# A change to a kernel

A Trainium2 kernel in raw Bass. Each change is traced through the code before it is run; then its result is given, and at the end why.

## The inputs

From the reference program:

~~~python
kernel_name = 'mk_gnn_resnorm_d4_gnn_r32_58aa83'
~~~

The reference program's inputs, by name, type and shape:

~~~text
x: float32 [3125, 128]
src: int32 [100000]
dst: int32 [100000]
edge_attr_9: float32 [100000, 9]
edge_weight: float32 [100000]
L0_gnn_gate_W: float32 [128, 128]
L0_gnn_gate_b: float32 [128]
L0_gnn_W1: float32 [128, 128]
L0_gnn_b1: float32 [128]
L0_gnn_W2: float32 [128, 128]
L0_gnn_b2: float32 [128]
L1_gnn_W: float32 [128, 128]
L1_gnn_b: float32 [128]
L2_gnn_W0: float32 [128, 256]
L2_gnn_b0: float32 [256]
L2_gnn_W1: float32 [256, 256]
L2_gnn_b1: float32 [256]
L2_gnn_W2: float32 [256, 256]
L2_gnn_b2: float32 [256]
L2_gnn_W3: float32 [256, 128]
L2_gnn_b3: float32 [128]
L3_gnn_w0: float32 [32, 1, 32]
L3_gnn_w1: float32 [32, 1, 32]
L3_gnn_w2: float32 [32, 1, 32]
L3_gnn_w3: float32 [32, 1, 32]
L3_gnn_w4: float32 [32, 1, 32]
~~~

## The kernel

This version passes the check below. Parts that the changes do not touch are left out, as marked.

~~~python
from contextlib import ExitStack
import concourse.bass as bass
from concourse import mybir
F32 = mybir.dt.float32
BF16 = mybir.dt.bfloat16
F16 = mybir.dt.float16
I32 = mybir.dt.int32
U32 = mybir.dt.uint32
ALU = mybir.AluOpType
ACT = mybir.ActivationFunctionType
AX = mybir.AxisListType
RMAX = bass.bass_isa.ReduceOp.max
RADD = bass.bass_isa.ReduceOp.add
P = 128
D = 128
N = 3125
E = 100000
NB = -(-N // P)
LAST = N - (NB - 1) * P
CW = 512
NCH = -(-N // CW)
GT = 4
NG = -(-E // (P * GT))
NT = NG * GT
WIN = 22
SW = N + WIN + 1
NLOOP = NB
FAR = 8192
# ... lines 29 to 34 stand in the diff
ROWW = NPARTS * D
NEIGHBORS = 10.0
class Counter:
    def __init__(self, sem):
        self.sem, self.value = sem, 0
class Engine:
    def __init__(self):
        self.steps = []
    def wait(self, *tokens):
        for token in tokens:
            if token is not None:
                self.steps.append(lambda e, t=token: e.wait_ge(t[0], t[1]))
    def run(self, fn, counter=None, by=1):
        if counter is None:
            self.steps.append(fn)
            return None
        counter.value += by
        self.steps.append(lambda e: fn(e).then_inc(counter.sem, by))
        return (counter.sem, counter.value)
    def chain(self, counter, *fns):
        token = None
        for fn in fns:
            self.wait(token)
            token = self.run(fn, counter)
        return token
    def emit(self, engine):
        self.flag = None
        for step in self.steps:
            step(engine)
def chunk_shape(c):
    if (c + 1) * CW <= N:
        return CW // P, P, CW
    assert N - c * CW == LAST
    return 1, LAST, LAST
def build_program(nc, a):
    with ExitStack() as ctx:
        def sb(name, shape, dt):
            return ctx.enter_context(nc.sbuf_tensor(name, shape, dt))
        def counter(name):
            return Counter(ctx.enter_context(nc.semaphore(name)))
        pe, dve, act, pool, sp = Engine(), Engine(), Engine(), Engine(), Engine()
# ... lines 76 to 81 stand in the diff
        U = sb("U", [P, NB * 2 * ROWW // 2], F32)
        agg_sb = sb("agg_sb", [P, 2, CW], F32)
        val = sb("val", [P, CW // P, D], F32)
        xres = sb("xres", [P, CW // P, D], F32)
        parts = sb("parts", [P, CW // P, NPARTS, D], BF16)
        w_sb = sb("w_sb", [P, 2, 2 * D], F32)
# ... lines 88 to 97 stand in the diff
        bias_col = sb("bias_col", [P, 2], F32)
        deg_sb = sb("deg_sb", [P, NB], F32)
        def carve(region, at, shape, dt):
            size = 1
            for s in shape:
                size *= s
            words = -(-size * (2 if dt in (BF16, F16) else 4) // 4)
            view = region[:, at:at + words]
            if dt != F32:
                view = view.bitcast(dt)
            view = view[:, 0:size]
            if len(shape) == 2:
                view = view.rearrange("p (a b) -> p a b", a=shape[0])
            if len(shape) == 3:
                view = view.rearrange("p (a b c) -> p a b c", a=shape[0], b=shape[1])
            return view, at + words
        at = 0
        src_i, at = carve(U, at, [NT], I32)
        dst_i, at = carve(U, at, [NT], I32)
        code_f, at = carve(U, at, [NT], F32)
        lo_f, at = carve(U, at, [NT], F32)
        off_f, at = carve(U, at, [NT], F32)
        code_iota, at = carve(U, at, [CODES], F16)
        lo_iota, at = carve(U, at, [P], F16)
        base_f, at = carve(U, at, [NG], F32)
        group_min, at = carve(U, at, [NG], F32)
        ident, at = carve(U, at, [P], BF16)
        code_hot, at = carve(U, at, [2 * GT, CODES], BF16)
        lo_hot, at = carve(U, at, [2, GT, P], BF16)
        window, at = carve(U, at, [2, CODES], BF16)
        assert at <= U.shape[1], at
# ... lines 129 to 135 stand in the diff
        e_off, at = carve(U, at, [NT], F32)
        win_iota, at = carve(U, at, [WIN], F32)
        hot, at = carve(U, at, [2, GT, WIN], F32)
        hot_w, at = carve(U, at, [2, GT, WIN], F32)
        k_at = U.shape[1] - NJ * D
        assert at <= k_at, at
        S_words = S[:, :, :].rearrange("p h d -> p (h d)").bitcast(F32)
        at = 0
        acc_j, at = carve(S_words, at, [NJ, SW], F32)
        attr, at = carve(S_words, at, [NT, NJ], F32)
        coef0, at = carve(S_words, at, [GT * NJ, WIN], F32)
        coef1, at = carve(S_words, at, [GT * NJ, WIN], F32)
        coef = [coef0, coef1]
# ... lines 149 to 155 stand in the diff
        g_iota, at = carve(U, at, [CW], F32)
        g_hot, at = carve(U, at, [CW], F32)
        g_zero, at = carve(U, at, [CW], BF16)
        g_rows, at = carve(U, at, [2 * ROWW], BF16)
        g_idx, at = carve(U, at, [1], U32)
        assert at <= k_at, at
        pa = ctx.enter_context(nc.psum_tensor("pa", [P, 4, 512], F32))
        pw = ctx.enter_context(nc.psum_tensor("pw", [P, 2, 512], F32))
        pd = ctx.enter_context(nc.psum_tensor("pd", [P, 512], F32))
        s_edges = counter("s_edges")
        s_const = counter("s_const")
        s_zero = counter("s_zero")
        s_prep = counter("s_prep")
        s_pred = counter("s_pred")
        s_code = counter("s_code")
        s_lo = counter("s_lo")
        s_win = counter("s_win")
        s_wcopy = counter("s_wcopy")
        s_wadd = counter("s_wadd")
        s_deg = counter("s_deg")
        s_sqrt = counter("s_sqrt")
# ... lines 177 to 182 stand in the diff
        s_w = counter("s_w")
        s_b = counter("s_b")
        s_agg = counter("s_agg")
        s_aggc = counter("s_aggc")
        s_out = counter("s_out")
        s_v = counter("s_v")
        s_a = counter("s_a")
        s_xl = counter("s_xl")
        s_xs = counter("s_xs")
# ... lines 192 to 194 left out
        s_lane = counter("s_lane")
# ... lines 196 to 201 left out
        s_accd = counter("s_accd")
# ... lines 203 to 209 left out
        s_g_done = counter("s_g_done")
        t_dst = sp.run(lambda e: e.dma_start(dst_i, a["dst"][:, 0:NT]), s_edges, 16)
        t_src = act.run(lambda e: e.dma_start(src_i, a["src"][:, 0:NT]), s_esrc, 16)
        def clear(engine, lo, hi):
            return engine.run(lambda e: e.memset(S[:, lo:hi, :].rearrange("p h d -> p (h d)").bitcast(F32), 0.0),
                              s_zero)
        pool.run(lambda e: e.iota(code_iota, pattern=[[1, CODES]], base=0, channel_multiplier=0,
                                  allow_small_or_imprecise_dtypes=True), s_const)
        pool.run(lambda e: e.iota(lo_iota, pattern=[[1, P]], base=0, channel_multiplier=0,
# ... lines 219 to 224 stand in the diff
                                                     base=0, pattern=[[-1, P]], channel_multiplier=1), s_const)
        clear(pool, 0, 12)
        t_clear = clear(dve, 12, NB)
        dve.wait(t_dst)
        t = dve.run(lambda e: e.tensor_copy(off_f, dst_i), s_prep)
        dve.wait(t)
        t = dve.run(lambda e: e.tensor_reduce(group_min, off_f.rearrange("p (g t) -> p g t", t=GT), AX.X, ALU.min),
                    s_prep)
        dve.wait(t)
        t_gmin = dve.run(lambda e: e.tensor_scalar(group_min, group_min, -1.0, None, ALU.mult), s_prep)
        pool.wait(t_gmin)
        t_base = pool.run(lambda e: e.partition_all_reduce(base_f, group_min, P, RMAX), s_pred)
        dve.wait(t_src, t_gmin)
        t_hi = dve.run(lambda e: e.tensor_scalar(dst_i, src_i, 7, None, ALU.arith_shift_right), s_prep)
        dve.wait(t_hi)
        t_code = dve.run(lambda e: e.tensor_copy(code_f, dst_i), s_prep)
        t_lo = dve.run(lambda e: e.tensor_scalar(src_i, src_i, P - 1, None, ALU.bitwise_and), s_prep)
        dve.wait(t_lo)
        t_lof = dve.run(lambda e: e.tensor_copy(lo_f, src_i), s_prep)
        dve.wait(t_base)
# ... lines 245 to 250 stand in the diff
        beyond = lo_hot.rearrange("p a b c -> p (a b c)").bitcast(F32)[:, 0:NT // 2]
        for h in range(2):
            half = off_f[:, h * (NT // 2):(h + 1) * (NT // 2)]
            dve.wait((s_prep.sem, s_prep.value))
            dve.run(lambda e, half=half: e.tensor_scalar(beyond, half, float(WIN), float(FAR), ALU.is_ge, ALU.mult),
                    s_prep)
            dve.wait((s_prep.sem, s_prep.value))
            t_off = dve.run(lambda e, half=half: e.tensor_tensor(half, half, beyond, ALU.add), s_prep)
        dve.wait(t_off)
        t_codes = dve.run(lambda e: e.scalar_tensor_tensor(out=code_f, in0=code_f, scalar=float(WIN), in1=off_f,
# ... lines 261 to 266 stand in the diff
            t_diag = dve.run(lambda e, h=h, n=n: e.tensor_copy(S[0:n, h, h * P:h * P + n], ident[0:n, 0:n]), s_zero)
        def one_hots(g):
            if g >= 2:
                dve.wait((s_win.sem, g - 1))
            for t in range(GT):
                col = slice(GT * g + t, GT * g + t + 1)
                dve.run(lambda e, t=t, col=col: e.tensor_scalar(lo_hot[:, g % 2, t], lo_iota, lo_f[:, col], None,
                                                                ALU.is_equal), s_lo)
                dve.run(lambda e, t=t, col=col: e.tensor_scalar(code_hot[:, (g % 2) * GT + t], code_iota,
                                                                code_f[:, col], None, ALU.is_equal), s_code)
        def add_window(g):
            pool.wait((s_wcopy.sem, g + 1))
            if g:
                pool.wait((s_wadd.sem, g))
            def step(e):
                first = e.value_load(base_i[0:1, g:g + 1], min_val=0, max_val=N - 1)
                place = S[:, :, bass.ds(first, WIN)]
                return e.tensor_tensor(place, place, window[:, g % 2].rearrange("p (h w) -> p h w", w=WIN), ALU.add)
            pool.run(step, s_wadd)
        dve.wait(t_codes)
        pool.wait(t_basei, t_diag)
        for g in range(NG):
            b = g % 2
            one_hots(g)
            pe.wait((s_lo.sem, GT * (g + 1)), (s_code.sem, GT * (g + 1)))
            if g >= 2:
                pe.wait((s_wcopy.sem, g - 1))
            for t in range(GT):
                for bank, (h0, h1) in enumerate(((0, HB), (HB, NB))):
                    last = t == GT - 1 and bank == 1
                    pe.run(lambda e, b=b, t=t, bank=bank, h0=h0, h1=h1: e.matmul(
                        pa[:, 2 * b + bank, 0:(h1 - h0) * WIN], lo_hot[:, b, t],
                        code_hot[:, b * GT + t, h0 * WIN:h1 * WIN], start=(t == 0), stop=(t == GT - 1)),
                        s_win if last else None)
            act.wait((s_win.sem, g + 1))
            if g >= 2:
                act.wait((s_wadd.sem, g - 1))
            act.run(lambda e, b=b: e.activation(window[:, b, 0:HB * WIN], pa[:, 2 * b, 0:HB * WIN], ACT.Copy))
            act.run(lambda e, b=b: e.activation(window[:, b, HB * WIN:CODES], pa[:, 2 * b + 1, 0:CODES - HB * WIN],
# ... lines 306 to 311 stand in the diff
            for h in range(NB):
                k = P if h < NB - 1 else LAST
                last = d == NB - 1 and h == NB - 1
                pe.run(lambda e, d=d, m=m, h=h, k=k: e.matmul(pd[0:m, d:d + 1], S[0:k, h, d * P:d * P + m],
                                                              ones[0:k, :], start=(h == 0), stop=(h == NB - 1)),
                       s_deg if last else None)
        t_deg = (s_deg.sem, 1)
        dve.wait(t_codes)
        t = dve.run(lambda e: e.memset(deg_sb[:, :], 0.0), s_prep)
        dve.wait(t, t_deg)
        dve.run(lambda e: e.tensor_copy(deg_sb[:, 0:NB - 1], pd[:, 0:NB - 1]), s_prep)
        t = dve.run(lambda e: e.tensor_copy(deg_sb[0:LAST, NB - 1:NB], pd[0:LAST, NB - 1:NB]), s_prep)
        dve.wait(t)
        dve.run(lambda e: e.tensor_reduce(flag_f[:, 0:1], deg_sb[:, :], AX.X, ALU.max), s_prep)
        t = dve.run(lambda e: e.tensor_reduce(flag_f[:, 1:2], deg_sb[:, :], AX.X, ALU.add), s_prep)
        pool.wait(t)
        pool.run(lambda e: e.partition_all_reduce(flag_f[:, 2:3], flag_f[:, 0:1], P, RMAX), s_pred)
        t = pool.run(lambda e: e.partition_all_reduce(flag_f[:, 3:4], flag_f[:, 1:2], P, RADD), s_pred)
        dve.wait(t)
        dve.run(lambda e: e.tensor_scalar(flag_f[:, 4:5], flag_f[:, 2:3], float(EXACT), None, ALU.is_ge), s_prep)
# ... lines 332 to 338 stand in the diff
        def load_flag(engine):
            engine.wait(t_flag)
# ... lines 341 to 347 stand in the diff
                engine.guard = e.If(engine.general > 0) if general else e.If(engine.general < 1)
                engine.guard.__enter__()
            engine.run(step)
        def end(engine):
            def step(e):
                engine.guard.__exit__(None, None, None)
            engine.run(step)
        tiles_done = [0]
        general_bank = [None]
        def general_prepare(u_read):
            begin(sp, True)
# ... lines 359 to 370 left out
        def general_chunk(c, tiles, out, done, table=None, row_at=0, coef=None, ready=None):
            width = chunk_shape(c)[2]
            first = tiles_done[0]
# ... lines 374 to 381 left out
            t_prepared = (s_g_vec.sem, s_g_vec.value)
            t_before = (s_g_done.sem, s_g_done.value) if s_g_done.value else None
# ... lines 384 to 387 left out
            t_iota = pool.run(lambda e: e.iota(g_iota, pattern=[[1, CW]], base=c * CW, channel_multiplier=0,
                                               allow_small_or_imprecise_dtypes=True), s_g_pool)
            if table is not None:
                pool.wait(ready)
                def gather(e):
                    with e.Fori(0, tiles) as i:
                        e.wait_ge(s_g_col.sem, i * 2 + (2 * first + 1))
                        e.sem_inc(s_g_tick.sem, 1)
                        e.indirect_dma_start(row, None, table, bass.IndirectOffsetOnAxis(ap=g_idx, axis=0)) \
                            .then_inc(landed.sem, 16)
# ... lines 398 to 402 left out
            def one_hots(e):
                with e.Fori(0, tiles) as i:
                    e.wait_ge(s_g_mm.sem, i + (first + 1))
                    e.tensor_copy(g_idx, g_src[:, bass.ds(i, 1)]).then_inc(s_g_col.sem, 1)
                    if f32:
                        ins = e.tensor_scalar(hot, g_iota[:, 0:width], g_dst[:, bass.ds(i, 1)],
                                              coef(i), ALU.is_equal, ALU.mult)
                    else:
                        ins = e.tensor_scalar(hot, g_iota[:, 0:width], g_dst[:, bass.ds(i, 1)], None, ALU.is_equal)
                    ins.then_inc(s_g_col.sem, 1)
            begin(dve, True)
            dve.wait(t_prepared, t_iota)
            dve.run(one_hots)
            end(dve)
            def products(e):
                if first == 0:
                    e.sem_inc(s_g_mm.sem, 1)
                e.matmul(out, g_zero[:, 0:P], g_zero[:, 0:width], start=True, stop=False, skip_group_check=True)
                with e.Fori(0, tiles) as i:
                    e.wait_ge(s_g_col.sem, i * 2 + (2 * first + 2))
                    if table is not None:
                        e.wait_ge(landed.sem, i * 16 + (rows_first + 16))
                    if f32:
                        ins = e.matmul(out, row, hot, start=False, stop=False, skip_group_check=True)
                    elif table is None:
                        ins = e.matmul(out, g_rows[:, 0:P], hot, start=False, stop=False, skip_group_check=True)
                    else:
                        for part in range(NPARTS):
                            at = row_at + part * D
                            ins = e.matmul(out, row[:, at:at + D], hot, start=False, stop=False,
                                           skip_group_check=True)
                    ins.then_inc(s_g_mm.sem, 1)
                ins = e.matmul(out, g_zero[:, 0:P], g_zero[:, 0:width], start=False, stop=True,
                               skip_group_check=True)
                ins.then_inc(s_g_done.sem, 1)
                if done is not None:
                    e.wait_ge(s_g_done.sem, t_done[1])
                    e.sem_inc(done.sem, 1)
            s_g_done.value += 1
            t_done = (s_g_done.sem, s_g_done.value)
            begin(pe, True)
            pe.wait(t_iota, general_bank[0])
# ... lines 445 to 448 left out
        for c in range(NCH):
            nq, m, width = chunk_shape(c)
# ... lines 451 to 475 left out
        t_dinv = dve.run(lambda e: e.reciprocal(dinv[:, :], dinv[:, :]), s_prep)
        sp.wait(t_dinv)
        t_dinv_tab = sp.run(lambda e: e.dma_start(dinv_tab.rearrange("(h p) -> p h", p=P), dinv[:, :],
                                                        allow_slow_non_contiguous=True), s_dt, 16)
        def wait_v(value=None):
            return (s_v.sem, s_v.value)
        state = {
            "unit": 0,
            "out_read": [None, None],
            "agg_free": [None] * 4,
            "agg_sb_read": None,
            "w_read": None,
# ... lines 488 to 493 stand in the diff
        }
        def load_weights(src, nin, nout, bias):
            sp.wait(state["w_read"])
            w = sp.run(lambda e: e.dma_start(w_sb[:, 0:nin, 0:nout * D], src), s_w, 16)
            sp.wait(state["bias_read"])
            b = None
            if bias is not None:
                b = sp.run(lambda e: e.dma_start(bias_sb[:, 0:nout * D], bias), s_b, 16)
            return w, b
        def load_residual(table, c):
# ... lines 504 to 510 left out
        def split_and_store(c, buf, table, half):
            nq, r, n = chunk_shape(c)
            v = buf[0:r, 0:nq, :]
            part = [parts[0:r, 0:nq, i, :] for i in range(NPARTS)]
# ... lines 515 to 550 left out
        def product(c, lhs_of, rhs_of, nin, t_w, wait_for):
# ... lines 552 to 554 left out
            pe.wait(t_w, wait_for, state["out_read"][bank])
            for q in range(nq):
                for i in range(nin):
                    last = q == nq - 1 and i == nin - 1
# ... lines 559 to 563 left out
        def dstep(fn, *tokens):
            dve.wait(wait_v() if s_v.value else None, *tokens)
# ... lines 566 to 578 left out
            state["out_read"][bank] = dstep(lambda e: e.tensor_tensor(v, out, dv, ALU.mult), t_out,
                                            state["val_stored"])
# ... lines 581 to 592 left out
        def load_parts(table, nhalf):
# ... lines 594 to 598 left out
            for i in range(5):
                full = per if i < 4 else per - 1
                h0 = i * per
# ... lines 602 to 610 left out
        def convolution(table_in, nin, nout, weights, bias, table_out=None, relu=False, x_in=None, x_out=None,
                        next_weights=None):
            fused = next_weights is not None
            t_w, t_b = load_weights(weights, nin, nout, next_weights if fused else bias)
            t_bc = None
            if fused:
                sp.wait(state["bias_col_read"])
                t_bc = sp.run(lambda e: e.dma_start(bias_col[:, :], bias), s_bc, 16)
                next_w = bias_sb[:, :].rearrange("p (i d) -> p i d", d=D)
            general_prepare(state["u_read"])
            view, t_parts, per = load_parts(table_in, nin)
            t_table = state["parts_stored"]
            t_x = [load_residual(x_in, 0) if x_in is not None else None]
            def aggregate(c, i):
                width = chunk_shape(c)[2]
                bank = 2 * (c % 2) + i
                pe.wait(state["agg_free"][bank])
                begin(pe, False)
                for h in range(NB):
# ... lines 630 to 635 stand in the diff
                        t = pe.run(lambda e, h=h, k=k, at=at, first=first, last=last: e.matmul(
                            pa[:, bank, 0:width], view[0:k, h, at:at + D], S[0:k, h, c * CW:c * CW + width],
                            start=first, stop=last), s_agg if last else None)
                end(pe)
                general_bank[0] = None
                general_chunk(c, NT + NLOOP, pa[:, bank, 0:width], s_agg, table_in, row_at=i * ROWW, ready=t_table)
                return t
            def copy_sums(c, i, t_sums):
                width, bank = chunk_shape(c)[2], 2 * (c % 2) + i
                act.wait(t_sums, state["agg_sb_read"])
                t = act.run(lambda e: e.activation(agg_sb[:, i, 0:width], pa[:, bank, 0:width], ACT.Copy), s_aggc)
                state["agg_free"][bank] = t
                return t
            def finish_fused(c, t_copied):
# ... lines 650 to 655 left out
                for o in range(2):
                    bank = state["unit"] % 2
                    state["unit"] += 1
                    pe.wait(t_w, t_copied, state["out_read"][bank])
# ... lines 660 to 665 left out
                for o, (bank, _) in enumerate(outs):
                    state["out_read"][bank] = dstep(lambda e, o=o, bank=bank: e.tensor_tensor(
                        agg_sb[:, o, 0:n], pw[:, bank, 0:n], flat[:, 0:n], ALU.mult), t, t_dr)
                    act.wait(state["out_read"][bank], t_bc)
# ... lines 670 to 679 left out
                state["out_read"][bank] = dstep(lambda e: e.tensor_tensor(v, out, dinv_of(c), ALU.mult), t_out,
                                                state["val_stored"])
# ... lines 682 to 705 left out
        def gate():
            t_w, t_b = load_weights(a["gate_w"], 1, 1, a["gate_b"])
            t_read = [None, None]
            def one_chunk(c):
# ... lines 710 to 714 left out
                bank, t_out = product(c, lambda i, q, r, c=c: agg_sb[:, c % 2, q * P:q * P + r],
                                      lambda i: w_sb[:, 0, 0:D], 1, t_w, t_xt)
                t_read[c % 2] = state["agg_sb_read"] = state["w_read"] = t_out
                v, x = views(c)
                out = out_view(c, bank)
                state["out_read"][bank] = state["bias_read"] = dstep(
                    lambda e, c=c: e.tensor_tensor(v, out, bias_of(c, 0), ALU.add), t_out, t_b)
                act.wait(wait_v())
                t = act.run(lambda e, v=v: e.activation(v, v, ACT.Sigmoid), s_a)
                state["x_read"] = dstep(lambda e, v=v, x=x: e.tensor_tensor(v, v, x, ALU.mult), t, t_x)
                dstep(lambda e, v=v, c=c: e.tensor_tensor(v, v, dinv_of(c), ALU.mult), t_dinv)
# ... lines 726 to 735 stand in the diff
            def coefficients(g):
                b = g % 2
                if g >= 2:
                    dve.wait((s_seg.sem, rows_read + g - 1))
                off = e_off[:, GT * g:GT * (g + 1)].unsqueeze(2).to_broadcast([P, GT, WIN])
                lane = win_iota.unsqueeze(1).to_broadcast([P, GT, WIN])
# ... lines 742 to 749 stand in the diff
                for t in range(GT):
# ... lines 751 to 783 stand in the diff
            sp.run(lambda e: e.dma_start(gather_idx, a["src"][:, 0:NT].bitcast(U32)), s_eload, 16)
            t = sp.run(lambda e: e.dma_start(e_off, offset_tab), s_eload, 16)
            end(sp)
            begin(pool, False)
            pool.wait(t_free)
            t_lane = pool.run(lambda e: e.iota(win_iota, pattern=[[1, WIN]], base=0, channel_multiplier=0,
                                               allow_small_or_imprecise_dtypes=True), s_lane)
            end(pool)
            return t, t_lane
        def weighted():
            t_table = state["val_stored"]
            t_free = state["u_read"]
            t_wt, t_b = load_weights(a["w_l1"], 1, 1, a["b_l1"])
            general_prepare(t_free)
            t_e, t_lane = load_edges(t_free)
            t_ew = sp.run(lambda e: e.dma_start(e_w, a["w"]), s_eload2, 16)
            dve.wait(t_free)
            t_acc = dve.run(lambda e: e.memset(acc, 0.0), s_accz)
            dve.wait(t_ew)
            begin(dve, False)
            dve.wait(t_lane)
            end(dve)
# ... lines 806 to 812 stand in the diff
                                  coef=lambda i: e_w[:, bass.ds(i, 1)], ready=t_table)
                begin(dve, True)
                dve.wait(t, t_acc)
                general_bank[0] = dve.run(lambda e, c=c, width=width: e.tensor_copy(
                    acc[:, c * CW:c * CW + width], pa[:, 0, 0:width]), s_g_vec)
                end(dve)
            begin(pe, False)
            pe.wait(t_added)
            end(pe)
            begin(pe, True)
            pe.wait(general_bank[0])
            end(pe)
# ... lines 825 to 842 left out
        def tensor_product():
            t_table = state["val_stored"]
            t_free = state["u_read"]
            general_prepare(t_free)
            t_e, t_lane = load_edges(t_free)
            sp.wait(t_free)
# ... lines 849 to 851 left out
            dve.wait(t_free)
            for j in range(NJ):
                t_acc = dve.run(lambda e, j=j: e.memset(acc_j[:, j], 0.0), s_accz)
            dve.wait(t_attr)
            for j in range(NJ):
                dve.run(lambda e, j=j: e.tensor_scalar(K_mat[:, j, 0:32], path_w[:, 0], path_c[:, j, 0:1], None,
                                                       ALU.mult), s_kmat)
                for k in range(3):
                    src = path_w[:, 1 if j < 4 else 2]
                    t_k = dve.run(lambda e, j=j, k=k, src=src: e.tensor_scalar(
                        K_mat[:, j, 32 + k:D:3], src, path_c[:, j, 1 + k:2 + k], None, ALU.mult), s_kmat)
            begin(dve, False)
            dve.wait(t_lane)
            end(dve)
            def coefs(e, g, b):
# ... lines 867 to 873 stand in the diff
                    width = chunk_shape(c)[2]
                    t = general_chunk(c, NT, pa[:, 0, 0:width], None, x_tab[2],
                                      coef=lambda i, j=j: attr_flat[:, bass.ds(i * NJ + j, 1)], ready=t_table)
                    begin(dve, True)
                    dve.wait(t, t_acc)
                    general_bank[0] = dve.run(lambda e, c=c, j=j, width=width: e.tensor_copy(
                        acc_j[:, j, c * CW:c * CW + width], pa[:, 0, 0:width]), s_g_vec)
                    end(dve)
            begin(pe, False)
            pe.wait(t_added)
            end(pe)
            begin(pe, True)
# ... lines 886 to 1005 left out
~~~

## The check

Each version is built for the chip and then run in the instruction-level simulator with its race detector on. The run must end, and the outputs must be finite and agree with the reference within bounds. A version can fail by a data race, a semaphore race, a deadlock, NaN or inf, wrong values, a read of memory that it has not written, or a refusal by the build. The simulator fills memory that was never written with NaN and refuses most reads of bytes that still belong to an earlier tile.

## Change 1, to the kernel above

~~~diff
--- before.py
+++ after.py
@@ -29,6 +29,14 @@
 HB = 13
 CODES = NB * WIN
 EXACT = 256
+BG = 8
+NDB = NG // 2 // BG
+NDG = NDB * BG
+NGG = NG - NDG
+BW = 152
+DT = NDG * GT
+SPILL = 11
+ACW = N + BW + 3
 NJ = 9
 LN_EPS = 1e-5
 NPARTS = 3
@@ -76,6 +84,9 @@
         narrow_tab = [nc.dram_tensor(f"narrow_tab{i}", (N, ROWW), BF16, kind="Internal").ap() for i in range(2)]
         wide_tab = [nc.dram_tensor(f"wide_tab{i}", (N, 2 * ROWW), BF16, kind="Internal").ap() for i in range(2)]
         x_tab = [nc.dram_tensor(f"x_tab{i}", (N, D), F32, kind="Internal").ap() for i in range(3)]
+        code_tab = nc.dram_tensor("code_tab", (P, DT), F32, kind="Internal").ap()
+        lo_tab = nc.dram_tensor("lo_tab", (P, DT), F32, kind="Internal").ap()
+        S_tab = nc.dram_tensor("S_tab", (P, SPILL, SW), BF16, kind="Internal").ap()
         dinv_tab = nc.dram_tensor("dinv_tab", (NB * P,), F32, kind="Internal").ap()
         offset_tab = nc.dram_tensor("offset_tab", (P, NT), F32, kind="Internal").ap()
         S = sb("S", [P, NB, SW], BF16)
@@ -88,10 +99,12 @@
         bias_sb = sb("bias_sb", [P, 2 * D], F32)
         dinv = sb("dinv", [P, NB], F32)
         base_i = sb("base_i", [P, NG], I32)
+        batch_rel = sb("batch_rel", [P, NDG], I32)
+        zero_col = sb("zero_col", [P, 1], F32)
         bn = sb("bn", [P, CW // P, 6], F32)
         mv = sb("mv", [P, CW // P, 2], F32)
         rstd = sb("rstd", [P, CW // P], F32)
-        flag_f = sb("flag_f", [P, 8], F32)
+        flag_f = sb("flag_f", [P, 12], F32)
         flag_i = sb("flag_i", [P, 1], I32)
         ones = sb("ones", [P, 1], BF16)
         one_f = sb("one_f", [P, 1], F32)
@@ -129,7 +142,7 @@
         U_bf = U[:, :].bitcast(BF16)
         NRING = 4
         at = 0
-        acc, at = carve(U, at, [SW], F32)
+        acc, at = carve(U, at, [ACW], F32)
         e_w, at = carve(U, at, [NT], F32)
         rows, at = carve(U, at, [NRING, GT, D], F32)
         gather_idx, at = carve(U, at, [NT], U32)
@@ -149,7 +162,22 @@
         path_w, at = carve(S_words, at, [3, D // 4], F32)
         path_c, at = carve(S_words, at, [NJ, 4], F32)
         K_mat, at = carve(U, k_at, [NJ, D], F32)
-        at = SW + NT
+        S_start = (NB - SPILL) * SW // 2
+        assert (NB - SPILL) * SW % 2 == 0
+        at = S_start
+        d_sum0, at = carve(S_words, at, [NB, BW], F32)
+        d_sum1, at = carve(S_words, at, [NB, BW], F32)
+        d_sum = [d_sum0, d_sum1]
+        d_x, at = carve(S_words, at, [NB, D], F32)
+        d_code, at = carve(S_words, at, [DT], F32)
+        d_lo, at = carve(S_words, at, [DT], F32)
+        d_w, at = carve(S_words, at, [NPARTS, DT], F32)
+        d_code_iota, at = carve(S_words, at, [CODES], F16)
+        d_lo_iota, at = carve(S_words, at, [P], F16)
+        d_code_hot, at = carve(S_words, at, [2 * GT, CODES], BF16)
+        d_lo_hot, at = carve(S_words, at, [2 * GT, NPARTS, P], BF16)
+        assert at <= S_words.shape[1], at
+        at = ACW + NT
         g_src, at = carve(U, at, [NT + NLOOP], U32)
         g_dst_i, at = carve(U, at, [NT + NLOOP], I32)
         g_dst, at = carve(U, at, [NT + NLOOP], F32)
@@ -177,6 +205,16 @@
         s_dt = counter("s_dt")
         s_dr = counter("s_dr")
         s_bc = counter("s_bc")
+        s_tabs = counter("s_tabs")
+        s_spill = counter("s_spill")
+        s_fill = counter("s_fill")
+        s_dload = counter("s_dload")
+        s_dprep = counter("s_dprep")
+        s_dhot = counter("s_dhot")
+        s_dwin = counter("s_dwin")
+        s_dadd = counter("s_dadd")
+        s_dzero = counter("s_dzero")
+        s_dmm = counter("s_dmm")
         s_esrc = counter("s_esrc")
         s_off = counter("s_off")
         s_u = [counter(f"s_u{i}") for i in range(5)]
@@ -219,6 +257,7 @@
                                   allow_small_or_imprecise_dtypes=True), s_const)
         pool.run(lambda e: e.memset(ones[:, :], 1.0), s_const)
         pool.run(lambda e: e.memset(one_f[:, :], 1.0), s_const)
+        pool.run(lambda e: e.memset(zero_col[:, :], 0.0), s_const)
         t_id = pool.run(lambda e: e.memset(ident, 0.0), s_const)
         pool.wait(t_id)
         t_const = pool.run(lambda e: e.affine_select(out=ident, in_=ident, compare_op=ALU.not_equal, fill=1.0,
@@ -245,6 +284,14 @@
         t = dve.run(lambda e: e.tensor_scalar(base_f, base_f, -1.0, None, ALU.mult), s_prep)
         dve.wait(t)
         t_basei = dve.run(lambda e: e.tensor_copy(base_i[:, :], base_f), s_prep)
+        first_g = base_f[:, NGG:NG].rearrange("p (b g) -> p b g", g=BG)
+        rel = group_min[:, 0:NDG]
+        t = dve.run(lambda e: e.tensor_tensor(rel.rearrange("p (b g) -> p b g", g=BG), first_g,
+                                              first_g[:, :, 0:1].to_broadcast([P, NDB, BG]), ALU.subtract), s_prep)
+        dve.wait(t)
+        dve.run(lambda e: e.tensor_copy(batch_rel[:, :], rel), s_prep)
+        dve.run(lambda e: e.tensor_reduce(flag_f[:, 7:8], rel, AX.X, ALU.max), s_prep)
+        dve.run(lambda e: e.tensor_reduce(flag_f[:, 8:9], rel, AX.X, ALU.min), s_prep)
         off_g = off_f.rearrange("p (g t) -> p g t", t=GT)
         dve.run(lambda e: e.tensor_tensor(off_g, off_g, base_f.unsqueeze(2).to_broadcast([P, NG, GT]), ALU.subtract),
                 s_prep)
@@ -261,6 +308,9 @@
                                                            op0=ALU.mult, op1=ALU.add), s_prep)
         sp.wait(t_off)
         t_offs = sp.run(lambda e: e.dma_start(offset_tab, off_f), s_off, 16)
+        sp.wait(t_codes)
+        sp.run(lambda e: e.dma_start(code_tab, code_f[:, NGG * GT:NT]), s_tabs, 16)
+        t_tabs = sp.run(lambda e: e.dma_start(lo_tab, lo_f[:, NGG * GT:NT]), s_tabs, 16)
         dve.wait(t_const, (s_zero.sem, s_zero.value))
         for h in range(NB):
             n = P if h < NB - 1 else LAST
@@ -306,6 +356,10 @@
                                                 ACT.Copy), s_wcopy)
             add_window(g)
         t_S = (s_wadd.sem, NG)
+        act.wait(t_S)
+        for h in range(NB - SPILL, NB):
+            k = h - (NB - SPILL)
+            t_spill = act.run(lambda e, h=h, k=k: e.dma_start(S_tab[:, k, :], S[:, h, :]), s_spill, 16)
         pe.wait(t_S, t_const)
         for d in range(NB):
             m = P if d < NB - 1 else LAST
@@ -332,7 +386,13 @@
         t = dve.run(lambda e: e.tensor_scalar(flag_f[:, 5:6], flag_f[:, 3:4], float(E + N), None, ALU.not_equal),
                     s_prep)
         dve.wait(t)
-        t = dve.run(lambda e: e.tensor_tensor(flag_f[:, 6:7], flag_f[:, 4:5], flag_f[:, 5:6], ALU.max), s_prep)
+        dve.run(lambda e: e.tensor_tensor(flag_f[:, 6:7], flag_f[:, 4:5], flag_f[:, 5:6], ALU.max), s_prep)
+        dve.run(lambda e: e.tensor_scalar(flag_f[:, 9:10], flag_f[:, 7:8], float(BW - WIN), None, ALU.is_gt), s_prep)
+        t = dve.run(lambda e: e.tensor_scalar(flag_f[:, 10:11], flag_f[:, 8:9], 0.0, None, ALU.is_lt), s_prep)
+        dve.wait(t)
+        t = dve.run(lambda e: e.tensor_tensor(flag_f[:, 9:10], flag_f[:, 9:10], flag_f[:, 10:11], ALU.max), s_prep)
+        dve.wait(t)
+        t = dve.run(lambda e: e.tensor_tensor(flag_f[:, 6:7], flag_f[:, 6:7], flag_f[:, 9:10], ALU.max), s_prep)
         dve.wait(t)
         t_flag = dve.run(lambda e: e.tensor_copy(flag_i[:, :], flag_f[:, 6:7]), s_prep)
         engines = {"pe": pe, "dve": dve, "act": act, "pool": pool, "sp": sp}
@@ -341,7 +401,7 @@
             def step(e):
                 engine.general = e.value_load(flag_i[0:1, 0:1], min_val=0, max_val=1)
             engine.run(step)
-        for engine in (pe, dve, pool, sp):
+        for engine in (pe, dve, act, pool, sp):
             load_flag(engine)
         def begin(engine, general):
             def step(e):
@@ -488,6 +548,7 @@
             "bias_read": None,
             "u_read": t_dinv,
             "bias_col_read": None,
+            "S_loaded": None,
             "x_read": None,
             "val_stored": None,
             "parts_stored": None,
@@ -630,6 +691,8 @@
                     k = P if h < NB - 1 else LAST
                     if h % per == 0 and c == 0 and i == 0:
                         pe.wait(t_parts[h // per])
+                    if h == NB - SPILL and c == 0 and i == 0:
+                        pe.wait(state["S_loaded"])
                     for part in range(NPARTS):
                         at = i * ROWW + part * D
                         first, last = h == 0 and part == 0, h == NB - 1 and part == NPARTS - 1
@@ -726,10 +789,8 @@
                 split_and_store(c, val, narrow_tab[0], 0)
             for c in range(NCH):
                 one_chunk(c)
-        def gather_groups(table, t_table, coefs, accumulator, ncoef, t_acc, t_edge):
+        def gather_groups(groups, table, t_table, coefs, accumulator, ncoef, t_acc, t_edge, between=None):
             rows_read = s_seg.value
-            for engine in (pool, dve, pe):
-                begin(engine, False)
             pool.wait(t_edge, t_table)
             dve.wait(t_edge, t_acc)
             width = ncoef * WIN
@@ -742,8 +803,10 @@
                 t = dve.run(lambda e: e.tensor_tensor(hot[:, b], off, lane, ALU.is_equal), s_hot)
                 dve.wait(t)
                 return dve.run(lambda e: coefs(e, g, b), s_hot)
+            pe.wait(*state["out_read"])
             t_coef = coefficients(0)
-            for g in range(NG):
+            added = [None, None]
+            for g in range(groups):
                 slot = g % NRING
                 if g >= NRING:
                     pool.wait((s_seg.sem, rows_read + g - NRING + 1))
@@ -751,33 +814,127 @@
                     index = bass.IndirectOffsetOnAxis(ap=gather_idx[:, GT * g + t:GT * g + t + 1], axis=0)
                     t_rows = pool.run(lambda e, slot=slot, t=t, index=index: e.indirect_dma_start(
                         rows[:, slot, t], None, table, index), s_rows[slot], 16)
-                pe.wait(t_coef, t_rows)
-                if g >= 2:
-                    pe.wait((s_accd.sem, acc_done[0] - 1))
+                pe.wait(t_coef, t_rows, added[g % 2])
                 for t in range(GT):
                     rhs = hot_w[:, g % 2, t] if ncoef == 1 else coef[g % 2][:, t * NJ:(t + 1) * NJ, :]
                     t_seg = pe.run(lambda e, g=g, t=t, slot=slot, rhs=rhs: e.matmul(
-                        pa[:, g % 2, 0:width], rows[:, slot, t], rhs, start=(t == 0), stop=(t == GT - 1)),
+                        pw[:, g % 2, 0:width], rows[:, slot, t], rhs, start=(t == 0), stop=(t == GT - 1)),
                         s_seg if t == GT - 1 else None)
-                if g + 1 < NG:
+                if between is not None:
+                    between(g)
+                if g + 1 < groups:
                     t_coef = coefficients(g + 1)
                 dve.wait(t_seg)
-                if g:
+                if s_accd.value:
                     dve.wait((s_accd.sem, s_accd.value))
                 def add(e, g=g):
                     first = e.value_load(base_i[0:1, g:g + 1], min_val=0, max_val=N - 1)
                     if ncoef == 1:
                         place = accumulator[:, bass.ds(first, WIN)]
-                        return e.tensor_tensor(place, place, pa[:, g % 2, 0:width], ALU.add)
+                        return e.tensor_tensor(place, place, pw[:, g % 2, 0:width], ALU.add)
                     place = accumulator[:, :, bass.ds(first, WIN)]
-                    sums = pa[:, g % 2, 0:width].rearrange("p (j w) -> p j w", w=WIN)
+                    sums = pw[:, g % 2, 0:width].rearrange("p (j w) -> p j w", w=WIN)
                     return e.tensor_tensor(place, place, sums, ALU.add)
-                t_added = dve.run(add, s_accd)
-                acc_done[0] = s_accd.value
-            for engine in (pool, dve, pe):
-                end(engine)
-            return t_added
-        acc_done = [0]
+                added[g % 2] = dve.run(add, s_accd)
+            return added[(groups - 1) % 2]
+        def dense_half(t_free, t_table, t_ew, t_acc):
+            sp.wait(t_spill, t_tabs)
+            sp.run(lambda e: e.dma_start(d_code, code_tab), s_dload, 16)
+            sp.run(lambda e: e.dma_start(d_lo, lo_tab), s_dload, 16)
+            sp.wait(t_table)
+            full = (NB - 1) * P
+            sp.run(lambda e: e.dma_start(d_x[:, 0:NB - 1, :], x_tab[0][0:full, :].rearrange("(h p) d -> p h d", p=P)),
+                   s_dload, 16)
+            t_load = sp.run(lambda e: e.dma_start(d_x[0:LAST, NB - 1, :], x_tab[0][full:N, :]), s_dload, 16)
+            pool.wait(t_spill)
+            pool.run(lambda e: e.iota(d_code_iota, pattern=[[1, CODES]], base=0, channel_multiplier=0,
+                                      allow_small_or_imprecise_dtypes=True), s_lane)
+            t_iota = pool.run(lambda e: e.iota(d_lo_iota, pattern=[[1, P]], base=0, channel_multiplier=0,
+                                               allow_small_or_imprecise_dtypes=True), s_lane)
+            w = e_w[:, NGG * GT:NT]
+            cut = [d_code_hot.rearrange("p a b -> p (a b)")[:, i * DT:(i + 1) * DT] for i in range(2)]
+            dve.wait(t_spill, t_ew)
+            t_w = dve.chain(s_dprep, lambda e: e.tensor_copy(cut[0], w),
+                            lambda e: e.tensor_copy(d_w[:, 0], cut[0]),
+                            lambda e: e.tensor_tensor(d_w[:, 2], w, cut[0], ALU.subtract),
+                            lambda e: e.tensor_copy(cut[1], d_w[:, 2]),
+                            lambda e: e.tensor_copy(d_w[:, 1], cut[1]),
+                            lambda e: e.tensor_tensor(d_w[:, 2], d_w[:, 2], cut[1], ALU.subtract))
+            dve.wait(t_w, t_iota, t_load)
+            pe.wait(*state["agg_free"])
+            win0, zero0, mm0 = s_dwin.value, s_dzero.value, s_dmm.value
+            def clear(b):
+                if b >= 2:
+                    act.wait((s_dmm.sem, mm0 + b - 1))
+                act.run(lambda e, b=b: e.activation(d_sum[b % 2].rearrange("p h d -> p (h d)"),
+                                                    zero_col[:, :].to_broadcast([P, NB * BW]), ACT.Copy), s_dzero)
+            def one_hots(k):
+                if k >= 2:
+                    dve.wait((s_dwin.sem, win0 + k - 1))
+                for t in range(GT):
+                    col, slot = GT * k + t, (k % 2) * GT + t
+                    dve.run(lambda e, col=col, slot=slot: e.tensor_scalar(
+                        d_code_hot[:, slot], d_code_iota, d_code[:, col:col + 1], None, ALU.is_equal), s_dhot)
+                    for part in range(NPARTS):
+                        dve.run(lambda e, col=col, slot=slot, part=part: e.tensor_scalar(
+                            d_lo_hot[:, slot, part], d_lo_iota, d_lo[:, col:col + 1],
+                            d_w[:, part, col:col + 1], ALU.is_equal, ALU.mult), s_dhot)
+                return (s_dhot.sem, s_dhot.value)
+            hots = {}
+            adds = {}
+            def windows(k):
+                b = k % 2
+                pe.wait(hots[k], adds.get(k - 2))
+                for t in range(GT):
+                    for part in range(NPARTS):
+                        for bank, (h0, h1) in enumerate(((0, HB), (HB, NB))):
+                            last = t == GT - 1 and part == NPARTS - 1
+                            pe.run(lambda e, b=b, t=t, part=part, bank=bank, h0=h0, h1=h1, last=last: e.matmul(
+                                pa[:, 2 * b + bank, 0:(h1 - h0) * WIN], d_lo_hot[:, b * GT + t, part],
+                                d_code_hot[:, b * GT + t, h0 * WIN:h1 * WIN], start=(t == 0 and part == 0),
+                                stop=last), s_dwin if last and bank == 1 else None)
+            def add_window(k):
+                b, batch = k % 2, k // BG
+                dve.wait((s_dwin.sem, win0 + k + 1), (s_dzero.sem, zero0 + batch + 1), adds.get(k - 1))
+                def step(e):
+                    first = e.value_load(batch_rel[0:1, k:k + 1], min_val=0, max_val=BW - WIN)
+                    for bank, (h0, h1) in enumerate(((0, HB), (HB, NB))):
+                        place = d_sum[batch % 2][:, h0:h1, bass.ds(first, WIN)]
+                        sums = pa[:, 2 * b + bank, 0:(h1 - h0) * WIN].rearrange("p (h w) -> p h w", w=WIN)
+                        ins = e.tensor_tensor(place, place, sums, ALU.add)
+                    return ins
+                adds[k] = dve.run(step, s_dadd)
+            def batch_products(b):
+                pe.wait(adds[(b + 1) * BG - 1], batch_added[0])
+                for h in range(NB):
+                    n = P if h < NB - 1 else LAST
+                    pe.run(lambda e, h=h, n=n: e.matmul(pd[:, 0:BW], d_x[0:n, h, :], d_sum[b % 2][0:n, h, :],
+                                                        start=(h == 0), stop=(h == NB - 1)),
+                           s_dmm if h == NB - 1 else None)
+            def add_batch(b):
+                dve.wait((s_dmm.sem, mm0 + b + 1), (s_accd.sem, s_accd.value))
+                def step(e):
+                    g = NGG + b * BG
+                    first = e.value_load(base_i[0:1, g:g + 1], min_val=0, max_val=N - 1)
+                    place = acc[:, bass.ds(first, BW)]
+                    return e.tensor_tensor(place, place, pd[:, 0:BW], ALU.add)
+                batch_added[0] = dve.run(step, s_accd)
+            batch_added = [None]
+            pe.wait(t_load)
+            clear(0)
+            hots[0] = one_hots(0)
+            def group(i):
+                if i < NDG:
+                    if i % BG == 0 and i // BG + 1 < NDB:
+                        clear(i // BG + 1)
+                    windows(i)
+                    if i + 1 < NDG:
+                        hots[i + 1] = one_hots(i + 1)
+                    add_window(i)
+                if i >= BG + 1 and (i - 1) % BG == 0 and (i - 1) // BG <= NDB:
+                    batch_products((i - 1) // BG - 1)
+                    add_batch((i - 1) // BG - 1)
+            return group
         def load_edges(t_free):
             sp.wait(t_free, t_offs)
             begin(sp, False)
@@ -806,7 +963,18 @@
             def coefs(e, g, b):
                 w = e_w[:, GT * g:GT * (g + 1)].unsqueeze(2).to_broadcast([P, GT, WIN])
                 return e.tensor_tensor(hot_w[:, b], hot[:, b], w, ALU.mult)
-            t_added = gather_groups(x_tab[0], t_table, coefs, acc, 1, t_acc, t_e)
+            for engine in (pool, dve, pe, act, sp):
+                begin(engine, False)
+            group = dense_half(t_free, t_table, t_ew, t_acc)
+            t_added = gather_groups(NGG, x_tab[0], t_table, coefs, acc, 1, t_acc, t_e, between=group)
+            assert NGG >= NDG + 2
+            sp.wait((s_dmm.sem, s_dmm.value), (s_dadd.sem, s_dadd.value))
+            for h in range(NB - SPILL, NB):
+                k = h - (NB - SPILL)
+                state["S_loaded"] = sp.run(lambda e, h=h, k=k: e.dma_start(S[:, h, :], S_tab[:, k, :]), s_fill, 16)
+            t_added = (s_accd.sem, s_accd.value)
+            for engine in (pool, dve, pe, act, sp):
+                end(engine)
             for c in range(NCH):
                 width = chunk_shape(c)[2]
                 t = general_chunk(c, NT, pa[:, 0, 0:width], None, x_tab[0],
@@ -867,7 +1035,11 @@
                 h = hot[:, b].unsqueeze(2).to_broadcast([P, GT, NJ, WIN])
                 at = attr[:, GT * g:GT * (g + 1), :].unsqueeze(3).to_broadcast([P, GT, NJ, WIN])
                 return e.tensor_tensor(coef[b].rearrange("p (t j) w -> p t j w", t=GT), h, at, ALU.mult)
-            t_added = gather_groups(x_tab[2], t_table, coefs, acc_j, NJ, t_acc, t_e)
+            for engine in (pool, dve, pe):
+                begin(engine, False)
+            t_added = gather_groups(NG, x_tab[2], t_table, coefs, acc_j, NJ, t_acc, t_e)
+            for engine in (pool, dve, pe):
+                end(engine)
             attr_flat = attr.rearrange("p t j -> p (t j)")
             for j in range(NJ):
                 for c in range(NCH):
~~~

### Trace

1. The diff in order.
- Constants: NB=25, LAST=53, NG=196, NT=784, NDB=12, NDG=96, NGG=100, DT=384, BW=152, SPILL=11, ACW=3280, CODES=550, SW=3148.
- DRAM: `code_tab`, `lo_tab`, `S_tab`. SBUF: `batch_rel`, `zero_col`, wider `flag_f`.
- U: `acc` widened, `g_*` start moved. S: `d_*` carved from word 22036.
- Ten semaphores. `zero_col` memset on Pool.
- DVE: `batch_rel` and flags 7, 8. SP: `code_tab`, `lo_tab` stores. ACT: 11 spill DMAs on `s_spill`.
- Flags 9, 10 merged into 6; ACT also loads the flag.
- `aggregate` waits for `S_loaded` at h=14.
- `gather_groups` uses `pw`, takes `groups` and `between`, and loses its guards.
- `dense_half` is new. `weighted` refills S. `tensor_product` gains the guards.

2. Space. U holds 9600 words. `acc` 3280, `e_w` 4064, `rows` 6112, `gather_idx` 6896, `e_off` 7680, `win_iota` 7702, `hot` 7878, `hot_w` 8054, against `k_at`=8448. The general region goes 4064, 6491, 7515, 7771, 8155, 8156: fits. In S (39350 words): 22036+7600=29636, `d_x` 32836, code and lo 33604, `d_w` 34756, iotas 35095, `d_code_hot` 37295, `d_lo_hot` 38831: fits.
SBUF bytes: 157400+38400+4096+2048+2048+3072+2048+1024+100+784+384+4+96+32+16+48+4+2+4+8+100 = 211718. Rounding each tensor to 32 gives 211968, against about 212,800 (about 208 KiB). It fits with about 800 bytes left.

3. Does `batch_rel` name the right groups? `first_g = base_f[:, NGG:NG]` covers groups 100..195; `first_g[:, :, 0:1]` is each batch's first base. `add_window(k)` reads `batch_rel[k]`, and `add_batch(b)` reads `base_i` at 100+8b. Window k=0 lands at 0, k=95 at base 195 minus base 188. Bases advance about 16 per group, so about 112, within 130. Larger or negative values raise flag 6. `group_min` was last read by the Pool reduce, and `dve.wait(t_base)` stands before. Bounds: 130+22=152 and 3124+152=3276, under 3280.

4. Weights. `cut[0]`, residual, `cut[1]`, residual form three bf16 parts; `dve.chain` waits after each link. `dve.wait(t_w, ...)` precedes `one_hots(0)`, which overwrites the `cut` bytes. `e_w` comes from `t_ew`. Numbers hold.

5. Loops by hand. At i=0, `clear(1)`, windows(0) waits `hots[0]`, then one_hots(1), add_window(0) waiting for dwin≥1 and dzero≥1. At i=2, one_hots(3) waits dwin≥2, so window 1 has released slot 1; windows(2) waits `adds[0]` before rewriting banks 0 and 1. At i=8, clear(2) waits dmm≥1. At i=9, `(9-1)//8`=1: products(0) waits `adds[7]`, then add_batch(0). At i=16, add_window(16) needs dzero≥3, which follows dmm≥1. At i=95 the last window is added; at i=97 products(11) runs, and NGG=100 reaches it. Each wait points to work placed earlier on its engine, so no cycle appears.

6. PSUM. The gather uses `pw` bank g%2, released by `added[g%2]`; `pe.wait(*state["out_read"])` covers earlier readers. `pa` is entered after `agg_free`. `pd` is read by DVE in add_batch, and `batch_products` waits `batch_added[0]`. Two engines never meet in a bank. DVE operands take one PSUM input each.

7. Last block: is any of `d_x` unwritten? `d_x[0:LAST, NB - 1, :]` is loaded with 53 rows, and the product reads `d_x[0:n]` with n=53. `d_sum` is cleared whole. `add_window` issues two adds and only the second signals; both run in the strict FIFO of VectorE, as two ACT copies do before `s_wcopy`.

8. Who may write the spilled half of S? The spill is `act.run(lambda e, h=h, k=k: e.dma_start(S_tab[:, k, :], S[:, h, :]), s_spill, 16)`, h=14..24, token 176. These DMAs read S words 22036 upward. Writers of those bytes in `dense_half`:
- SP: `sp.wait(t_spill, t_tabs)` first.
- Pool: `pool.wait(t_spill)`.
- DVE: `dve.wait(t_spill, t_ew)`.
- ACT: `clear(0)` and `clear(1)` write `d_sum[0]` and `d_sum[1]`, words 22036..29635, S rows 14 to 18. The only wait is `if b >= 2: act.wait((s_dmm.sem, mm0 + b - 1))`, which these two skip.

9. Could ACT be ordered after the spill by another path? ACT issued the DMAs, but issue is not completion; the Trainium skill's DMA page says only the full completion increment shows that a DMA is finished. `s_spill` is a new semaphore, so unchanged hidden lines cannot wait for it; its printed waits are the three above. ACT takes no token from SP, DVE or Pool between those waits and `clear(0)`; `begin(act, False)` adds only a branch. Its earlier `t_sums` waits order it behind PE reads of S, not behind the DMA reads. clear(2) is ordered, through dmm, DVE and `t_spill`. So clears 0 and 1 are unordered against the reads of S rows 14..18. In time the spill ends far earlier, so values stay right, yet nothing orders the pair.

10. `code_tab` and `lo_tab` read `code_f` and `lo_f` in U; `t_tabs` is waited only in `dense_half`, while `load_parts` refills U for earlier convolutions. Its issuing lines are left out; if they use SP, the loads would follow on the same queue with no semaphore. This may be a second unordered pair of the same kind, but hidden lines keep it open.

11. Refill. `sp.wait((s_dmm.sem, s_dmm.value), (s_dadd.sem, s_dadd.value))` follows the last product, which follows all windows, all adds and their clears. `aggregate` waits `S_loaded` at h=14 in the first chunk. Closed. `s_accd` continues in `tensor_product` through `if s_accd.value`, also consistent.

12. Weighing. Values, space, bounds and progress hold. The fault met first is the ACT zeroing of `d_sum` against ACT's own spill DMAs, present on every schedule since no wait exists. The U stores come second, as a possibility. What remains for a pass is a detector that takes a DMA as ordered with its issuing engine's later compute. The forecast is a data race.

Verdict before the run: it fails with a data race (chance of passing: 30 in 100).

### Result

The version failed with a data race.

~~~text
RaceCondition: Single-core race (core 0)
WRITE(S) without proper synchronization with prior op READ(S) that updates s_spill to 16, but this WRITE only waited on s_spill >= 0. The prior op is SDMA packets on HWDGE queue of Activation (qActDynamicHW) engines 0,1,2,3,4,5,6,7,8,9,10,11,12,13,14,15 (#1 on engine 0).
Prior Instruction I-1338 : ACT DMACopy wait:S[s_wadd]>=196 out=[dt.bfloat16@S_tab_set:[[34628, 128], [1, 3148]]] in=[dt.bfloat16@S_set+44072:[[78700, 128], [1, 3148]]] queue=qActDynamicHW mode=Copy oob_is_err=True cce_op=AluOpType.bypass single_packet=False ant_dge_precooked=True  update:S[s_spill]+=16
Current Instruction I-1502 : ACT Activation out=[dt.float32@S_set+22036:[[39350, 128], [1, 3800]]] in=[dt.float32@zero_col_set:[[1, 128], [0, 3800]], 0, 1, 0] func=ActivationFunctionType.Copy  update:S[s_dzero]++1
~~~

## Trying a fix

Steps 8 and 9 found it: I-1502 is `clear(0)`, writing 3800 words from 22036, `d_sum[0]`; I-1338 reads row 14 from bf16 element 44072, the same bytes, toward `s_spill`. ACT needs `t_spill`. Step 10's unawaited `t_tabs` likely deserves a wait on SP before later U loads.

~~~diff
--- before.py
+++ after.py
@@ -535,5 +535,5 @@
         dve.wait(t)
         t_dinv = dve.run(lambda e: e.reciprocal(dinv[:, :], dinv[:, :]), s_prep)
-        sp.wait(t_dinv)
+        sp.wait(t_dinv, t_tabs)
         t_dinv_tab = sp.run(lambda e: e.dma_start(dinv_tab.rearrange("(h p) -> p h", p=P), dinv[:, :],
                                                         allow_slow_non_contiguous=True), s_dt, 16)
@@ -922,4 +922,5 @@
             batch_added = [None]
             pe.wait(t_load)
+            act.wait(t_spill)
             clear(0)
             hots[0] = one_hots(0)
~~~

The count 176 covers all eleven spill DMAs, so both unguarded clears follow every read of rows 14 to 24. Those DMAs depend only on `t_S`, and the two stores only on `t_codes`, so neither added wait can close a cycle. No space or count changes. The remaining risk is a fault later in the weighted stage, such as the refill or the shared PSUM banks, which this stop hid; traced by hand these hold. Chance of passing: 77 in 100.

The patched version passed the check.

The run confirms that `act.wait(t_spill)` cures the race: clears 0 and 1 now follow the spill. It gives up only their overlap with those copies. "The same bytes" is too wide: row 14 is the first 1574 of the 3800 words cleared. The `t_tabs` wait is a guess at left-out lines, was not tested alone, and may be order that SP already had. The patched version was not run on a chip.

## Why change 1 failed

The rule is in the Trainium skill's DMA page: issuing a copy does not complete it, and only the full completion increment shows that it is done. Before the change no copy spilled S, and the printed lines of `weighted` wrote nothing into it, so ACT needed no such wait.

On a chip the order is equally absent, and a late read would spill zeros into `S_tab` and later refill S with them. Other stages likely run in between, so corruption is unlikely in practice.

The trace in hindsight. The forecast was right, and steps 8 and 9 decided it.

The carve ends, the 211718 and 211968 byte totals, token 176, rows 14 to 18 and the loop trips all recount.

Step 5 gives a false reason for the absence of a cycle. `clear(2)` is placed at i=8 and waits for dmm≥1, which products(0) signals, and that is placed later, at i=9. No cycle appears because nothing on the way to products(0) needs `clear(2)`: it needs `adds[7]`, and the first add that waits for `clear(2)` is `add_window(16)`.

Step 10 rested on left-out lines and stays open, and the pass does not show whether the wait on `t_tabs` was needed. The step also overlooked that a missing semaphore on the same queue does not by itself leave these pairs unordered. Within one ring, that is one queue of one DMA engine, a later packet's write comes after an earlier packet's read; only packets on different rings would need the wait.

To carry over. When bytes that a DMA reads are reused, list every engine that writes them, the engine that issued the DMA included. For each compute write, find what orders it behind the DMA's reads: for example its own wait for the full count, or a token from work that waited, as for `clear(2)`. Check the first trips, where a guard such as `if b >= 2` drops the wait.
